# A change to a kernel

A Trainium2 kernel in raw Bass. Each change is traced through the code before it is run; then its result is given, and at the end why.

## The inputs

From the reference program:

~~~python
kernel_name = 'mk_adaln_d1_jaxref_r4_9dfe2f'
~~~

The reference program's inputs, by name, type and shape:

~~~text
L0_attn_x: float32 [4, 512, 512]
L0_attn_wq_down: float32 [512, 192]
L0_attn_wq_up: float32 [192, 2048]
L0_attn_wq_rope: float32 [192, 1024]
L0_attn_wkv_down: float32 [512, 128]
L0_attn_wk_up: float32 [128, 2048]
L0_attn_wv_up: float32 [128, 2048]
L0_attn_wk_rope: float32 [512, 64]
L0_attn_wo: float32 [2048, 512]
L0_ffn_router_w: float32 [16, 512]
L0_ffn_w_gate: float32 [16, 512, 352]
L0_ffn_w_up: float32 [16, 512, 352]
L0_ffn_w_down: float32 [16, 352, 512]
L0_ffn_sh_gate: float32 [512, 1408]
L0_ffn_sh_up: float32 [512, 1408]
L0_ffn_sh_down: float32 [1408, 512]
L0_ffn_sh_gate_w: float32 [512, 1]
L0_c: float32 [4, 512]
L0_wmod: float32 [512, 3072]
~~~

## The kernel

This version passes the check below. Parts that the changes do not touch are left out, as marked.

~~~python
from contextlib import ExitStack
import concourse.bass as bass
from concourse import mybir
F32 = mybir.dt.float32
F32R = mybir.dt.float32r
BF16 = mybir.dt.bfloat16
U32 = mybir.dt.uint32
I32 = mybir.dt.int32
ALU = mybir.AluOpType
ACT = mybir.ActivationFunctionType
AX = mybir.AxisListType
P = 128
B, L, H = 4, 512, 512
NH, HD, RD = 16, 128, 64
QR, KVR = 192, 128
E, TOPK, IM, ISH = 16, 4, 352, 1408
N = B * L
KC = H // P
TT = L // P
NT = N // P
QX = QR - P
SCALE = 1.0 / float(HD + RD) ** 0.5
# ... lines 23 to 25 left out
HG = 4
NG = NH // HG
# ... lines 28 to 30 left out
RW = E + 1
TS = 256
TILES = N * TOPK // TS + E
CHUNKS = TILES * TS // P
IC = [(0, 128), (128, 128), (256, 96)]
NI = len(IC)
WIDTH = [max(256, (i + 1) * P) for i in range(TT)]
def r32(ap):
    return ap.bitcast(F32)
# ... lines 40 to 43 left out
def hold(eng, sem, value, passed):
    eng.wait_ge(sem, value)
    eng.sem_inc(passed, 1)
def setup_block(nc, t, d):
    with ExitStack() as ctx:
        def sb(name, shape, dt=F32):
            return ctx.enter_context(nc.sbuf_tensor(name, shape, dt))
        def sem(name):
            return ctx.enter_context(nc.semaphore(name))
# ... lines 53 to 59 left out
        mod_rows = sb("mod_rows", [B, 4, H])
# ... lines 61 to 72 left out
        ps = ctx.enter_context(nc.psum_tensor("ps_setup", [P, 8, 512], F32))
# ... lines 74 to 80 left out
        wo_loaded = [sem(f"wo_loaded{quarter}") for quarter in range(NG)]
# ... lines 82 to 110 left out
        def load_wo(sp, quarter):
            first = quarter * HG
            sp.dma_start(wo[:, first % (2 * HG):first % (2 * HG) + HG, :],
                         d["wo"].rearrange("(h p) n -> p h n", p=HD)[:, first:first + HG, :]).then_inc(
                wo_loaded[quarter], 16)
        @block.sync
        def _(sp):
            sp.dma_start(c_row[:, :], d["c"]).then_inc(c_loaded, 16)
            sp.dma_start(t["ident"][:, :], d["ident"]).then_inc(consts_loaded, 16)
# ... lines 120 to 127 left out
            for h in range(NH):
# ... lines 129 to 131 left out
                sp.dma_start(r32(d["head_w"][h]), r32(head_w[:, h % 2, :, :].rearrange("p s c -> p (s c)"))).then_inc(
# ... lines 133 to 136 left out
            for par in range(2):
                sp.wait_ge(head_stored[par], 16 * NH // 2)
# ... lines 139 to 157 left out
        def _(act):
# ... lines 159 to 171 left out
            for dst, src, at, width in pieces:
                act.dma_start(down_raw[:, :, dst:dst + width], src[:, :, at:at + width]).then_inc(down_loaded, 16)
            act.dma_start(rw_row[0:E, :], d["router_w"]).then_inc(router_loaded, 16)
            act.dma_start(rw_row[E:RW, :], d["sh_gate_w"].rearrange("n a -> a n")).then_inc(router_loaded, 16)
            for name in ("rope_q", "rope_kc", "rope_ks"):
                act.dma_start(t[name][:, :], d[name]).then_inc(tables_loaded, 16)
            for h in range(NH):
# ... lines 179 to 182 left out
                nc.scalar.activation(head_w[:, h % 2, 2, :], ps[:, M_PS[h % 2], P:2 * P], ACT.Copy).then_inc(m_hi, 1)
                act.wait_ge(o_mm, h + 1)
                nc.scalar.activation(t["wo_hi"][:, h, :], ps[:, O_PS[h % 2], :], ACT.Copy).then_inc(o_hi, 1)
# ... lines 186 to 191 left out
            act.dma_start(d["mod_rows"], mod_rows[:, :, :]).then_inc(gates_stored, 16)
            act.wait_ge(gates_stored, 16)
        def turn(pe, h):
            if h % (NH // 2) == 0:
                pe.wait_ge(up_loaded[h // (NH // 2)], 64)
            if h >= 2:
                pe.wait_ge(turned_copied, h - 1)
            cols = slice(h * HD, (h + 1) * HD)
            bank = T_PS[h % 2]
            ident = t["ident"]
            nc.tensor.transpose(ps[:, bank, 0:P], wq_up[:, cols], ident[:, :])
            nc.tensor.transpose(ps[:, bank, P:P + QX], wq_up1[:, cols], ident[0:QX, 0:QX])
            nc.tensor.transpose(ps[:, bank, P + QX:2 * P], wq_up1[:, cols], ident[0:QX, 0:QX])
            nc.tensor.transpose(ps[:, bank, 2 * P:3 * P], wk_up[:, cols], ident[:, :])
            nc.tensor.transpose(ps[:, bank, 3 * P:4 * P], wv_up[:, cols], ident[:, :]).then_inc(turned, 1)
        @block.tensor
        def _(pe):
# ... lines 209 to 215 left out
            for h in range(NH):
# ... lines 217 to 226 left out
                if h % HG == 0:
                    pe.wait_ge(wo_loaded[h // HG], 16)
# ... lines 229 to 253 left out
        def split_products(dve, h):
            dve.wait_ge(m_hi, h + 1)
            nc.vector.tensor_tensor(head_w[:, h % 2, 1, :], ps[:, M_PS[h % 2], 0:P], r32(head_w[:, h % 2, 0, :]),
                                    ALU.subtract).then_inc(m_lo, 1)
            nc.vector.tensor_tensor(head_w[QX:P, h % 2, 2, :], ps[QX:P, M_PS[h % 2], P:2 * P],
                                    r32(head_w[QX:P, h % 2, 2, :]), ALU.subtract).then_inc(m_lo, 1)
            dve.wait_ge(rope_hi, h + 1)
            for half in range(2):
                out = slice(half * RD, (half + 1) * RD)
                nc.vector.tensor_tensor(head_w[QX:P, h % 2, 5, out], wqr1[QX:P, h * RD:(h + 1) * RD],
                                        r32(head_w[QX:P, h % 2, 5, out]), ALU.subtract).then_inc(rope1_lo, 1)
            dve.wait_ge(o_hi, h + 1)
            nc.vector.tensor_tensor(t["wo_lo"][:, h, :], ps[:, O_PS[h % 2], :], r32(t["wo_hi"][:, h, :]),
                                    ALU.subtract).then_inc(o_lo, 1)
        def take_mod(dve, j):
# ... lines 269 to 275 left out
            if kind < 2:
                nc.vector.tensor_scalar_add(mod_rows[:, 2 + kind, :], ps[0:B, C_PS, :], float(kind)).then_inc(
# ... lines 278 to 281 left out
            nc.vector.scalar_tensor_tensor(gate_abs[:, :], gate_row[:, :], -1.0, gate_row[:, :],
                                           ALU.mult, ALU.max).then_inc(gate_step, 1)
            nc.vector.tensor_scalar(gate_sgn[:, :], gate_row[:, :], 0.0, 2.0, ALU.is_ge,
                                    ALU.mult).then_inc(gate_step, 1)
# ... lines 286 to 288 left out
            nc.vector.scalar_tensor_tensor(mod_rows[:, half, :], gate_sgn[:, :], -1.0, gate_abs[:, :],
                                           ALU.add, ALU.mult).then_inc(gates_ready, 1)
        @block.vector
        def _(dve):
# ... lines 293 to 296 left out
            nc.vector.reciprocal(c_silu[:, :], c_silu[:, :]).then_inc(c_step, 1)
            dve.wait_ge(c_step, 2)
            nc.vector.tensor_tensor(c_silu[:, :], c_row[:, :], c_silu[:, :], ALU.mult).then_inc(c_step, 1)
            dve.wait_ge(consts_loaded, 32)
            nc.vector.tensor_copy(t["mask"][:, :], mask_f[:, :]).then_inc(mask_ready, 1)
            nc.vector.tensor_copy(t["ident_b"][:, :], t["ident"][:, :]).then_inc(mask_ready, 1)
# ... lines 303 to 305 left out
            for h in range(NH):
# ... lines 307 to 314 left out
                if h == NMOD + 1:
                    dve.wait_ge(router_mm, 1)
                    nc.vector.tensor_copy(t["router_T"][:, :, :].rearrange("p k e -> p (k e)"),
                                          ps[:, R_PS, 0:KC * RW]).then_inc(router_ready, 1)
# ... lines 319 to 322 left out
                if 2 <= h <= KC + 1:
                    dve.wait_ge(down_hi, h - 1)
                    nc.vector.tensor_tensor(t["down_lo"][:, h - 2, :], down_raw[:, h - 2, :],
                                            r32(t["down_hi"][:, h - 2, :]), ALU.subtract).then_inc(down_lo, 1)
            split_products(dve, NH - 1)
def attention_block(nc, t, d):
    with ExitStack() as ctx:
        def sb(name, shape, dt=F32):
            return ctx.enter_context(nc.sbuf_tensor(name, shape, dt))
        def sem(name):
            return ctx.enter_context(nc.semaphore(name))
# ... lines 334 to 339 stand in the diff
        stats = sb("stats", [P, TT, 6])
        mv = sb("mv", [P, TT, 2])
        std = sb("std", [P, TT])
        rstd = sb("rstd", [P, TT])
        mod_b = sb("mod_b", [P, 2 * KC])
# ... lines 345 to 349 left out
        kv_hi = sb("kv_hi", [P, L], F32R)
        kv_lo = sb("kv_lo", [P, L], F32R)
        kr_hi = sb("kr_hi", [P, L], F32R)
        kr_lo = sb("kr_lo", [P, L], F32R)
        v_hi = sb("v_hi", [P, TT, KVR], F32R)
# ... lines 355 to 360 stand in the diff
        qr_lo = sb("qr_lo", [P, 2, L], F32R)
        mx = sb("mx", [P, 2, TT])
        nmx = sb("nmx", [P, 2, TT])
        sums = sb("sums", [P, 2, TT])
        rsum = sb("rsum", [P, 2, TT])
        pt_hi = sb("pt_hi", [P, TT, L], F32R)
        pt_lo = sb("pt_lo", [P, TT, L], F32R)
        gated = sb("gated", [P, 2, H])
        ps = ctx.enter_context(nc.psum_tensor("ps_attn", [P, 8, 512], F32))
        QC, QRP, S0, PT, CT = 0, 1, 2, 6, 7
        PROJ = [0, 1, 6, 7, 2]
        x_loaded = sem("x_loaded")
        ga_loaded = sem("ga_loaded")
        head_loaded = [sem(f"head_loaded{par}") for par in range(2)]
        x1_stored = sem("x1_stored")
        h2_stored = sem("h2_stored")
        mod_loaded = sem("mod_loaded")
        scaled_ready = sem("scaled_ready")
# ... lines 379 to 384 stand in the diff
        normed_T = sem("normed_T")
        mod_ready = sem("mod_ready")
        full_ready = sem("full_ready")
        h_hi_ready = sem("h_hi_ready")
        h_lo_ready = sem("h_lo_ready")
        proj_mm = sem("proj_mm")
        lat_hi = sem("lat_hi")
        lat_lo = sem("lat_lo")
        kv_full_ready = sem("kv_full_ready")
        kr_parts = sem("kr_parts")
        kr_full_ready = sem("kr_full_ready")
# ... lines 396 to 402 stand in the diff
        qr_hi_ready = sem("qr_hi_ready")
        qr_lo_ready = sem("qr_lo_ready")
        qc_hi_ready = sem("qc_hi_ready")
        qc_lo_ready = sem("qc_lo_ready")
        scores_mm = sem("scores_mm")
        mx_ready = sem("mx_ready")
        nmx_ready = sem("nmx_ready")
        exp_done = sem("exp_done")
# ... lines 411 to 414 left out
        pt_lo_ready = sem("pt_lo_ready")
        ctx_mm = sem("ctx_mm")
        ctx_hi_ready = sem("ctx_hi_ready")
        ctx_lo_ready = sem("ctx_lo_ready")
        out_mm = sem("out_mm")
        gated_ready = sem("gated_ready")
# ... lines 421 to 427 stand in the diff
                for semaphore in seeded:
                    pool.sem_inc(semaphore, 1)
        def after(eng, semaphore, n):
            eng.wait_ge(semaphore, n + 1)
        block = ctx.enter_context(nc.Block())
        def steps(eng, b, step):
            step(b, 0, 0, first=True)
            with eng.Fori(0, NG - 1) as g:
                for j in range(1, HG + 1):
                    step(b, g * HG + j, j)
            for j in range(1, HG + 1):
                step(b, (NG - 1) * HG + j, j, last=(j >= HG - 1), tail=(j == HG))
        def at_head(b, k):
# ... lines 441 to 470 stand in the diff
                for part, ready, name in ((h_hi, h_hi_ready, "h2_hi"), (h_lo, h_lo_ready, "h2_lo")):
# ... lines 472 to 477 stand in the diff
        def _(pool):
# ... lines 479 to 485 stand in the diff
            def rope_low(b, k, par):
                n = at_head(b, k)
                pool.wait_ge(qr_hi_ready, n + 1)
                nc.gpsimd.tensor_tensor(qr_lo[:, par, :], qr_full[:, :], r32(qr_hi[:, par, :]),
                                        ALU.subtract).then_inc(qr_lo_ready, 1)
# ... lines 491 to 497 stand in the diff
                        nc.gpsimd.tensor_tensor(xt[:, tile, :], xt[:, tile, :], gated[:, tile % 2, :],
                                                ALU.add).then_inc(x_added, 1)
            with pool.Fori(0, B) as b:
                after(pool, h2_stored, b * 48)
                h_lows(b * 2)
                pool.wait_ge(kr_parts, b * 2 + 2)
                nc.gpsimd.tensor_tensor(full[:, 3, :], full[:, 1, :], full[:, 2, :], ALU.add).then_inc(
                    kr_full_ready, 1)
                pool.wait_ge(lat_hi, b * 5 + 5)
                nc.gpsimd.tensor_tensor(kr_lo[:, :], full[:, 3, :], r32(kr_hi[:, :]), ALU.subtract).then_inc(
                    kr_lo_ready, 1)
                rope_low(b, 0, 0)
# ... lines 510 to 526 stand in the diff
            def probs_high(b, k, i):
                done = at_head(b, k) * TT
                act.wait_ge(probs_T, done + (i + 1))
                if i == 0:
                    after(act, ctx_mm, at_head(b, k))
                nc.scalar.activation(pt_hi[:, 0:i + 1, i * P:(i + 1) * P],
                                     ps[:, PT, 0:(i + 1) * P].rearrange("p (k q) -> p k q", q=P),
                                     ACT.Copy).then_inc(pt_hi_ready, 1)
            def exps(b, k, par, i):
                act.wait_ge(nmx_ready, at_head(b, k) * TT + (i + 1))
                nc.scalar.activation(probs[:, par, i, 0:(i + 1) * P], ps[:, S0 + i, 0:(i + 1) * P], ACT.Exp,
                                     bias=nmx[:, par, i:i + 1], scale=SCALE,
                                     accum_out=sums[:, par, i:i + 1]).then_inc(exp_done, 1)
            def step(b, k, j, first=False, last=False, tail=False):
                for i in range(TT):
# ... lines 542 to 545 left out
                    if not tail:
                        exps(b, k, j % 2, i)
                if not first:
                    after(act, ctx_mm, at_head(b, k))
                    if j == 1:
# ... lines 551 to 558 stand in the diff
                act.wait_ge(v_T, b + 1)
                nc.scalar.activation(v_hi[:, :, :].rearrange("p t c -> p (t c)"), ps[:, 3, :], ACT.Copy).then_inc(
                    lat_hi, 1)
                act.wait_ge(kr_full_ready, b + 1)
# ... lines 563 to 578 stand in the diff
                for bank, slot, mm, free in ((QRP, 3, qr_mm, qr_full_ready), (QC, 0, qc_mm, qc_lo_ready)):
                    after(pe, free, n)
                    three(nc, ps[:, bank, :], head_w[:, par, slot, :], head_w[:, par, slot + 1, :], q0_hi[:, :],
                          q0_lo[:, :], True, False)
                    nc.tensor.matmul(ps[:, bank, :], head_w[:, par, slot + 2, :], q1_hi2[:, :], start=False,
# ... lines 584 to 586 left out
            def score(b, k, par, i, first):
                n = at_head(b, k)
                if i == 0:
                    after(pe, qc_lo_ready, n + 1)
                    after(pe, qr_lo_ready, n + 1)
                after(pe, exp_done, n * TT if first else n * TT + (i + 1 - TT))
                out = ps[:, S0 + i, 0:WIDTH[i]]
                q, keys = slice(i * P, (i + 1) * P), slice(0, WIDTH[i])
                three(nc, out, qc_hi[:, par, q], qc_lo[:, par, q], kv_hi[:, keys], kv_lo[:, keys], True, False)
                nc.tensor.matmul(ps[:, S0 + i, i * P:(i + 1) * P], t["ident_b"][:, :], t["mask"][:, :], start=False,
                                 stop=False, skip_group_check=True)
                three(nc, out, qr_hi[:, par, q], qr_lo[:, par, q], kr_hi[:, keys], kr_lo[:, keys], False,
                      True).then_inc(scores_mm, 1)
            def turn_probs(b, k, par, i, after_out=False):
                n = at_head(b, k)
                pe.wait_ge(probs_ready, n * TT + (i + 1))
                after(pe, pt_lo_ready, n * TT + i)
                if after_out:
                    after(pe, gated_ready, n)
                for c in range(i + 1):
                    last = nc.tensor.transpose(ps[:, PT, c * P:(c + 1) * P], probs[:, par, i, c * P:(c + 1) * P],
                                               t["ident"][:, :])
                last.then_inc(probs_T, 1)
            def context(b, k):
# ... lines 611 to 619 left out
                nc.tensor.matmul(ps[:, CT, :], v_lo[:, 0, :], pt_hi[:, 0, :], start=False,
                                 stop=True).then_inc(ctx_mm, 1)
            def project_out(b, k):
                n = at_head(b, k)
                after(pe, ctx_lo_ready, n)
                for tile in range(TT):
                    bank = PT + tile % 2
                    if tile >= 2:
                        after(pe, gated_ready, n - HG + (tile - 1))
                    for j in range(HG):
                        q = slice(tile * P, (tile + 1) * P)
                        head = bass.ds(k + (j - HG), 1) if not isinstance(k, int) else slice(k + j - HG, k + j - HG + 1)
# ... lines 632 to 634 left out
                        last = nc.tensor.matmul(ps[:, bank, :], ctx_lo[:, j, q], w_hi, start=False,
                                                stop=(j == HG - 1))
                    last.then_inc(out_mm, 1)
            def step(b, k, j, first=False, last=False, tail=False):
                for i in range(TT):
# ... lines 640 to 643 left out
                    if not tail:
                        score(b, k, j % 2, i, first)
                if not first:
                    context(b, k - 1)
                if j == HG:
# ... lines 649 to 655 stand in the diff
                    cols = slice(m * P, (m + 1) * P)
                    for c in range(KC):
                        last = three(nc, ps[:, bank, :], t["down_hi"][:, c, cols], t["down_lo"][:, c, cols],
                                     h_hi[:, c, :], h_lo[:, c, :], c == 0, c == KC - 1)
                    last.then_inc(proj_mm, 1)
                pe.wait_ge(kv_full_ready, b + 1)
                for i in range(TT):
                    last = nc.tensor.transpose(ps[:, 3, i * P:(i + 1) * P], full[:, 0, i * P:(i + 1) * P],
                                               t["ident"][:, :])
                last.then_inc(v_T, 1)
                pe.wait_ge(lat_lo, b * 4 + 2)
                queries(b, 0, 0)
# ... lines 668 to 675 stand in the diff
                    for c in range(KC):
# ... lines 677 to 704 stand in the diff
                        nc.vector.tensor_copy(full[:, c, :], ps[:, S0 + c, :]).then_inc(full_ready, 1)
# ... lines 706 to 711 stand in the diff
                n = at_head(b, k)
                dve.wait_ge(qr_mm, n + 1)
                after(dve, qr_lo_ready, n)
                nc.vector.tensor_tensor(qr_full[:, :], ps[:, QRP, :], t["rope_q"][:, :], ALU.mult).then_inc(
                    qr_full_ready, 1)
                after(dve, qr_full_ready, n + 1)
                nc.vector.tensor_copy(qr_hi[:, par, :], qr_full[:, :]).then_inc(qr_hi_ready, 1)
                dve.wait_ge(qc_hi_ready, n + 1)
                low(qc_lo[:, par, :], ps[:, QC, :], qc_hi[:, par, :], qc_lo_ready)
            def probs_low(b, k, i):
                dve.wait_ge(pt_hi_ready, at_head(b, k) * TT + (i + 1))
                out = (slice(None), slice(0, i + 1), slice(i * P, (i + 1) * P))
                low(pt_lo[out], ps[:, PT, 0:(i + 1) * P].rearrange("p (k q) -> p k q", q=P), pt_hi[out],
                    pt_lo_ready)
            def maxima(b, k, par, i):
                done = at_head(b, k) * TT
                dve.wait_ge(scores_mm, done + (i + 1))
                nc.vector.reduce_max(mx[:, par, i:i + 1], ps[:, S0 + i, 0:(i + 1) * P], AX.X).then_inc(mx_ready, 1)
                dve.wait_ge(mx_ready, done + (i + 1))
                nc.vector.tensor_scalar(nmx[:, par, i:i + 1], mx[:, par, i:i + 1], -SCALE, None,
                                        ALU.mult).then_inc(nmx_ready, 1)
            def normalize(b, k, par, i):
                done = at_head(b, k) * TT
                after(dve, exp_done, done + (i + 1))
                nc.vector.reciprocal(rsum[:, par, i:i + 1], sums[:, par, i:i + 1]).then_inc(rsum_ready, 1)
                dve.wait_ge(rsum_ready, done + (i + 1))
                nc.vector.tensor_scalar(probs[:, par, i, 0:(i + 1) * P], probs[:, par, i, 0:(i + 1) * P],
                                        rsum[:, par, i:i + 1], None, ALU.mult).then_inc(probs_ready, 1)
            def step(b, k, j, first=False, last=False, tail=False):
                for i in range(TT):
# ... lines 742 to 745 left out
                    if not tail:
# ... lines 747 to 749 left out
                if not tail:
                    normalize(b, k, j % 2, TT - 1)
                if not first:
                    dve.wait_ge(ctx_hi_ready, at_head(b, k))
                    low(ctx_lo[:, j - 1, :], ps[:, CT, :], ctx_hi[:, j - 1, :], ctx_lo_ready)
                if j == HG:
                    for tile in range(TT):
                        done = at_head(b, k) - HG + tile
                        after(dve, out_mm, done + 1)
                        if tile >= 2:
# ... lines 760 to 771 stand in the diff
                low(q1_lo[:, :], ps[0:QX, 1, :], q1_hi2[0:QX, :], lat_lo)
                dve.wait_ge(lat_hi, b * 5 + 3)
                nc.vector.tensor_copy(full[:, 0, :], ps[:, 6, :]).then_inc(kv_full_ready, 1)
                low(kv_lo[:, :], ps[:, 6, :], kv_hi[:, :], lat_lo)
                dve.wait_ge(proj_mm, b * 5 + 5)
                nc.vector.tensor_tensor(full[:, 1, :], ps[:, 7, :], t["rope_kc"][:, :], ALU.mult).then_inc(kr_parts, 1)
                nc.vector.tensor_tensor(full[:, 2, :], ps[:, 2, :], t["rope_ks"][:, :], ALU.mult).then_inc(kr_parts, 1)
                dve.wait_ge(lat_hi, b * 5 + 4)
# ... lines 780 to 792 stand in the diff
            return outer.enter_context(nc.sbuf_tensor(name, shape, dt))
        t = {"logits": sb("logits", [P, NT, RW])}
        with ExitStack() as attn:
# ... lines 796 to 804 stand in the diff
            sa("mod", [P, B, 2 * KC])
            sa("router_T", [P, KC, RW])
            sa("down_hi", [P, KC, DOWN], F32R)
            sa("down_lo", [P, KC, DOWN], F32R)
            sa("wo_hi", [P, NH, H], F32R)
            sa("wo_lo", [P, NH, H], F32R)
# ... lines 811 to 813 left out
def shape_constants():
# ... lines 815 to 818 left out
    return {
        "ident": np.eye(P, dtype=np.float32),
        "expert_ids": np.tile(np.arange(E, dtype=np.float32), (P, 1)),
        "before": np.tile(np.tril(np.ones((E, E), np.float32), -1).reshape(1, -1), (P, 1)),
# ... lines 823 to 828 left out
        "mask": np.triu(np.full((P, P), MASKED, np.float32), 1),
# ... lines 830 to 833 left out
def route_block(nc, t, d):
    with ExitStack() as ctx:
        def sb(name, shape, dt=F32):
            return ctx.enter_context(nc.sbuf_tensor(name, shape, dt))
        def sem(name):
            return ctx.enter_context(nc.semaphore(name))
        expert_ids = sb("expert_ids", [P, E])
        before = sb("before", [P, E, E])
# ... lines 842 to 867 left out
        ps = ctx.enter_context(nc.psum_tensor("ps_route", [P, 2, 512], F32))
# ... lines 869 to 893 left out
        def _(act):
            nc.scalar.activation(t["shared_weight"][:, :], t["logits"][:, :, E], ACT.Exp, scale=-1.0).then_inc(
# ... lines 896 to 906 left out
        def _(dve):
            done = [0]
            def step(ins):
                done[0] += 1
                ins.then_inc(step_done, 1)
                dve.wait_ge(step_done, done[0])
            def wide(ap, n=E):
                return ap.unsqueeze(2).to_broadcast([P, NT, n])
            logits = t["logits"][:, :, 0:E]
            step(nc.vector.tensor_reduce(top_logit[:, :], logits, AX.X, ALU.max))
            nc.vector.tensor_tensor(probs[:, :, :], logits, wide(top_logit[:, :]), ALU.subtract).then_inc(
# ... lines 918 to 940 left out
            nc.vector.tensor_tensor(member[:, :, :], member[:, :, :], chosen[:, 3, :, :], ALU.add).then_inc(
# ... lines 942 to 976 left out
def shared_block(nc, t, d):
    with ExitStack() as ctx:
        def sb(name, shape, dt=F32):
            return ctx.enter_context(nc.sbuf_tensor(name, shape, dt))
        def sem(name):
            return ctx.enter_context(nc.semaphore(name))
        acc = t["acc"]
        h_hi = sb("h2_hi", [P, KC, N], F32R)
        h_lo = sb("h2_lo", [P, KC, N], F32R)
# ... lines 986 to 995 left out
        ps = ctx.enter_context(nc.psum_tensor("ps_shared", [P, 8, 512], F32))
# ... lines 997 to 1011 left out
        def _(sp):
# ... lines 1013 to 1018 left out
            for part, name in ((h_hi, "h2_hi"), (h_lo, "h2_lo")):
                for b in range(B):
                    cols = slice(b * L, (b + 1) * L)
                    sp.dma_start(r32(part[:, :, cols]), r32(d[name][:, :, cols].rearrange("c p n -> p c n"))).then_inc(
# ... lines 1023 to 1026 left out
        def _(pool):
# ... lines 1028 to 1032 left out
            for s in range(NS):
# ... lines 1034 to 1040 left out
                nc.gpsimd.tensor_tensor(dn_lo[:, par, :, :], dn_raw[:, :, :], r32(dn_hi[:, par, :, :]),
                                        ALU.subtract).then_inc(w_lo_ready, 1)
                for tb in range(B):
                    for i, (_, rows) in enumerate(IC):
                        m = (s * B + tb) * NI + i
                        pool.wait_ge(act_hi_ready, m + 1)
                        nc.gpsimd.tensor_tensor(act_lo[0:rows, i, :], act_full[0:rows, m % 2, :],
                                                r32(act_hi[0:rows, i, :]), ALU.subtract).then_inc(act_lo_ready, 1)
# ... lines 1049 to 1052 left out
        def _(act):
            for m in range(NS * B * NI):
                i, (_, rows) = m % NI, IC[m % NI]
                act.wait_ge(up_mm, m + 1)
                nc.scalar.activation(silu[0:rows, m % 2, :], ps[0:rows, 2 * (m % 2), :], ACT.Silu).then_inc(
# ... lines 1058 to 1061 left out
                nc.scalar.activation(act_hi[0:rows, i, :], act_full[0:rows, m % 2, :], ACT.Copy).then_inc(
# ... lines 1063 to 1093 left out
        def _(dve):
            for s in range(NS):
# ... lines 1096 to 1103 left out
                for tb in range(B):
                    for i, (_, rows) in enumerate(IC):
# ... lines 1106 to 1109 left out
                        nc.vector.tensor_tensor(act_full[0:rows, m % 2, :], silu[0:rows, m % 2, :],
                                                ps[0:rows, 2 * (m % 2) + 1, :], ALU.mult).then_inc(act_full_ready, 1)
                    for i in range(TT):
                        tile = tb * TT + i
                        done = s * B * TT + tile
                        dve.wait_ge(down_mm, done + 1)
                        weight = t["shared_weight"][:, tile:tile + 1]
                        if s == 0:
                            nc.vector.tensor_scalar(acc[:, tile, :], ps[:, Y + i, :], weight, None,
                                                    ALU.mult).then_inc(y_added, 1)
                        else:
                            dve.wait_ge(y_added, done - B * TT + 1)
                            nc.vector.scalar_tensor_tensor(acc[:, tile, :], ps[:, Y + i, :], weight, acc[:, tile, :],
                                                           ALU.mult, ALU.add).then_inc(y_added, 1)
def routed_block(nc, t, d):
    with ExitStack() as ctx:
        def sb(name, shape, dt=F32):
            return ctx.enter_context(nc.sbuf_tensor(name, shape, dt))
        def sem(name):
            return ctx.enter_context(nc.semaphore(name))
        S = TS // P
        table = sb("table_in", [P, 2 * CHUNKS], I32)
        ident = sb("ident_moe", [P, P])
# ... lines 1133 to 1135 left out
        h_hi = sb("h_tile_hi", [P, KC, TS], F32R)
        h_lo = sb("h_tile_lo", [P, KC, TS], F32R)
# ... lines 1138 to 1148 left out
        ps = ctx.enter_context(nc.psum_tensor("ps_routed", [P, 8, 512], F32))
# ... lines 1150 to 1161 left out
        h_hi_ready = sem("h_tile_hi_ready")
        h_lo_ready = sem("h_tile_lo_ready")
# ... lines 1164 to 1170 left out
        passed = {name: sem(f"passed2_{name}") for name in ("sp", "pool")}
        seeded = (gu_lo_ready, dn_lo_ready, turned, h_lo_ready, act_full_ready, act_lo_ready, down_mm,
                  y_ready, *y_stored)
        with nc.Block() as seeds:
            @seeds.gpsimd
            def _(pool):
                for semaphore in seeded:
                    pool.sem_inc(semaphore, 2)
        def after(eng, semaphore, n):
            eng.wait_ge(semaphore, n + 2)
# ... lines 1181 to 1190 left out
        def _(sp):
            sp.dma_start(table[:, :], d["table"].rearrange("(p c) a -> p (c a)", p=P)).then_inc(table_loaded, 16)
            sp.dma_start(ident[:, :], d["ident"]).then_inc(table_loaded, 16)
# ... lines 1194 to 1204 left out
        def _(pool):
            def gather(j, par):
# ... lines 1207 to 1212 left out
                for s in range(S):
                    nc.gpsimd.indirect_dma_start(
                        rows_in[:, par, s, :], None, d["h2_rows"],
                        bass.IndirectOffsetOnAxis(ap=index[:, par, 2 * s:2 * s + 1], axis=0)).then_inc(gathered[par], 16)
            def gu_low(j, par, c):
                pool.wait_ge(gu_hi_ready, j * KC + (c + 1))
                ins = nc.gpsimd.tensor_tensor(gu_lo[:, par, c, :], gu_raw[:, par, c, :], r32(gu_hi[:, par, c, :]),
                                              ALU.subtract)
                if c == KC - 1:
                    ins.then_inc(gu_lo_ready, 1)
            def act_low(j, i):
                rows = IC[i][1]
                pool.wait_ge(act_hi_ready, j * NI + (i + 1))
                nc.gpsimd.tensor_tensor(act_lo[0:rows, i, :], act_full[0:rows, i, :], r32(act_hi[0:rows, i, :]),
                                        ALU.subtract).then_inc(act_lo_ready, 1)
# ... lines 1228 to 1242 left out
        def _(act):
            def h_high(j):
                for half in range(2):
                    act.wait_ge(turned, j + (1 + 2))
                    nc.scalar.activation(h_hi[:, 2 * half:2 * half + 2, :].rearrange("p c n -> p (c n)"),
                                         ps[:, T + half, :], ACT.Copy).then_inc(h_hi_ready, 1)
            def body(j, par, ending=False, last=False):
                for i, (_, rows) in enumerate(IC):
                    act.wait_ge(up_mm, j * NI + (i + 1))
                    nc.scalar.activation(silu[0:rows, i % 2, :], ps[0:rows, U + i, 0:TS], ACT.Silu).then_inc(
                        silu_ready, 1)
                    act.wait_ge(act_full_ready, j * NI + (i + 1 + 2))
                    nc.scalar.activation(act_hi[0:rows, i, :], act_full[0:rows, i, :], ACT.Copy).then_inc(
# ... lines 1256 to 1275 left out
        def _(pe):
            def turn(j, par):
                pe.wait_ge(gathered[par], of_parity(j, par, 16 * S))
                after(pe, h_lo_ready, (j - 1) * 2 + 2)
                for c in range(KC):
                    for s in range(S):
                        at = (c % 2) * TS + s * P
                        last = nc.tensor.transpose(ps[:, T + c // 2, at:at + P],
                                                   rows_in[:, par, s, c * P:(c + 1) * P], ident[:, :])
                last.then_inc(turned, 1)
# ... lines 1286 to 1311 left out
        def _(dve):
# ... lines 1313 to 1317 left out
            def dn_low(j, par):
                dve.wait_ge(dn_hi_ready, j + 1)
                nc.vector.tensor_tensor(dn_lo[:, par, :, :], dn_raw[:, par, :, :], r32(dn_hi[:, par, :, :]),
                                        ALU.subtract).then_inc(dn_lo_ready, 1)
            def h_low(j):
                for half in range(2):
                    dve.wait_ge(h_hi_ready, j * 2 + (half + 1))
                    out = (slice(None), slice(2 * half, 2 * half + 2))
                    nc.vector.tensor_tensor(h_lo[out].rearrange("p c n -> p (c n)"), ps[:, T + half, :],
                                            r32(h_hi[out].rearrange("p c n -> p (c n)")),
                                            ALU.subtract).then_inc(h_lo_ready, 1)
            def activate(j, i):
                rows = IC[i][1]
                dve.wait_ge(silu_ready, j * NI + (i + 1))
                after(dve, act_lo_ready, (j - 1) * NI + (i + 1)) if not isinstance(j, int) or j else None
                nc.vector.tensor_tensor(act_full[0:rows, i, :], silu[0:rows, i % 2, :], ps[0:rows, U + i, TS:2 * TS],
                                        ALU.mult).then_inc(act_full_ready, 1)
# ... lines 1335 to 1358 left out
def combine_block(nc, t, d):
    with ExitStack() as ctx:
        def sb(name, shape, dt=F32):
            return ctx.enter_context(nc.sbuf_tensor(name, shape, dt))
        def sem(name):
            return ctx.enter_context(nc.semaphore(name))
        R = 4
# ... lines 1366 to 1377 left out
        def _(sp):
            for b in range(B):
                sp.dma_start(gb[:, b, :], d["mod_rows"][b:b + 1, 1, :].to_broadcast([P, H])).then_inc(loaded[b], 16)
# ... lines 1381 to 1386 left out
        def _(pool):
            for i in range(NT):
                if i >= R:
                    pool.wait_ge(summed, 5 * (i - R) + 3)
                for k in range(TOPK):
                    nc.gpsimd.indirect_dma_start(
                        yk[:, i % R, k, :], None, d["y"],
                        bass.IndirectOffsetOnAxis(ap=t["slot"][:, i, k:k + 1], axis=0)).then_inc(y_in[i % R], 16)
# ... lines 1395 to 1413 left out
        def sb(name, shape, dt=F32):
            t[name] = ctx.enter_context(nc.sbuf_tensor(name, shape, dt))
# ... lines 1416 to 1467 left out
~~~

## The check

Each version is built for the chip and then run in the instruction-level simulator with its race detector on. The run must end, and the outputs must be finite and agree with the reference within bounds. A version can fail by a data race, a semaphore race, a deadlock, NaN or inf, wrong values, a read of memory that it has not written, or a refusal by the build. The simulator fills memory that was never written with NaN and refuses most reads of bytes that still belong to an earlier tile. The race detector takes semaphore waits and drains, with what follows from them, as order. Queue order serves between TensorE's matmuls and transposes, except in the row-tile case below; on another engine it does not order a compute instruction's write after an earlier compute instruction's read, whatever the distance. It also counts as data races, when nothing orders them, two engines on one PSUM bank and 32-partition quadrant, reads included; two matmuls from different row tiles of one tiling mode into one bank and quadrant; and two Pool instructions in which different Q7 cores both read or both write the same 16 partitions, the cores being counted from each operand's start partition. A wait on an engine's compute instruction covers its earlier compute instructions. Most reads of SBUF or PSUM bytes last written under another tensor's name are refused, padding included.

## Change 1, to the kernel above

~~~diff
--- before.py
+++ after.py
@@ -334,6 +334,7 @@
         xt = sb("xt", [P, TT, H])
         probs = sb("probs", [P, 2, TT, L])
         normed, full = probs[:, 1, :, :], probs[:, 0, :, :]
+        xn = sb("xn", [P, TT, H])
         ctx_hi = sb("ctx_hi", [P, HG, L], F32R)
         ctx_lo = sb("ctx_lo", [P, HG, L], F32R)
         h_hi, h_lo = ctx_hi, ctx_lo
@@ -355,6 +356,7 @@
         v_lo = sb("v_lo", [P, TT, KVR], F32R)
         head_w = sb("head_w_in", [P, 2, SLOTS, P], F32R)
         qc_hi = sb("qc_hi", [P, 2, L], F32R)
+        mod2 = r32(qc_hi[:, :, :])
         qc_lo = sb("qc_lo", [P, 2, L], F32R)
         qr_full = sb("qr_full", [P, L])
         qr_hi = sb("qr_hi", [P, 2, L], F32R)
@@ -379,6 +381,7 @@
         rows_ready = sem("rows_ready")
         stats_ready = sem("stats_ready")
         mv_ready = sem("mv_ready")
+        xn_loaded = sem("xn_loaded")
         std_ready = sem("std_ready")
         rstd_ready = sem("rstd_ready")
         normed_ready = sem("normed_ready")
@@ -396,7 +399,7 @@
         kr_lo_ready = sem("kr_lo_ready")
         v_T = sem("v_T")
         zeros_ready = sem("zeros_ready")
-        passed = {name: sem(f"passed_{name}") for name in ("sp", "pool", "dve")}
+        passed = {name: sem(f"passed_{name}") for name in ("sp", "pool", "dve", "act")}
         qr_mm = sem("qr_mm")
         qc_mm = sem("qc_mm")
         qr_full_ready = sem("qr_full_ready")
@@ -421,7 +424,7 @@
         x_added = sem("x_added")
         logits_mm = sem("logits_mm")
         logits_ready = sem("logits_ready")
-        seeded = (x1_stored, normed_ready, gated_ready, qc_mm, h2_stored, qr_full_ready, qc_lo_ready, exp_done, pt_lo_ready, ctx_lo_ready, logits_ready, h_lo_ready, qr_lo_ready, ctx_mm, out_mm)
+        seeded = (x1_stored, gated_ready, qc_mm, h2_stored, qr_full_ready, qc_lo_ready, exp_done, pt_lo_ready, ctx_lo_ready, logits_ready, logits_mm, h_lo_ready, qr_lo_ready, ctx_mm, out_mm)
         with nc.Block() as seeds:
             @seeds.gpsimd
             def _(pool):
@@ -441,30 +444,33 @@
             return b * NH + k
         @block.sync
         def _(sp):
-            with sp.Fori(0, B) as b:
-                hold(sp, x1_stored, 1 + b * 16, passed["sp"])
-                hold(sp, normed_ready, 1 + b * (2 * TT), passed["sp"])
-                sp.dma_start(xt[:, :, :], d["x"][bass.ds(b, 1)].rearrange("a (t p) n -> p (a t) n", p=P)).then_inc(
-                    x_loaded, 16)
+            def batch(b, last=False):
                 hold(sp, gated_ready, 1 + b * (NG * TT), passed["sp"])
                 sp.dma_start(ga_b[:, :], d["mod_rows"][bass.ds(b, 1), 0, :].to_broadcast([P, H])).then_inc(ga_loaded, 16)
                 for h in range(2):
                     hold(sp, qc_mm, 1 + at_head(b, 0), passed["sp"])
                     sp.dma_start(r32(head_w[:, h, :, :].rearrange("p s c -> p (s c)")),
                                  r32(d["head_w"][h])).then_inc(head_loaded[h], 16)
+                hold(sp, x1_stored, 1 + b * 16, passed["sp"])
+                sp.dma_start(xt[:, :, :], d["x"][bass.ds(b, 1)].rearrange("a (t p) n -> p (a t) n", p=P)).then_inc(
+                    x_loaded, 16)
                 with sp.Fori(1, NH // 2) as pair:
                     for h in range(2):
                         hold(sp, qc_mm, 1 + at_head(b, pair * 2 + (h - 1)), passed["sp"])
                         sp.dma_start(r32(head_w[:, h, :, :].rearrange("p s c -> p (s c)")),
                                      r32(d["head_w"][bass.ds(pair * 2 + h, 1)].rearrange("a p s -> (a p) s"))
                                      ).then_inc(head_loaded[h], 16)
+                if not last:
+                    hold(sp, normed_T, b * (2 * KC) + KC, passed["sp"])
+                    sp.dma_start(xn[:, :, :], d["x"][bass.ds(b + 1, 1)].rearrange("a (t p) n -> p (a t) n", p=P)
+                                 ).then_inc(xn_loaded, 16)
+                hold(sp, scores_mm, b * (NH * TT) + NH * TT, passed["sp"])
+                for row in range(2):
+                    sp.dma_start(mod2[:, row, :], d["mod_rows"][bass.ds(b, 1), 2 + row, :].to_broadcast([P, H])
+                                 ).then_inc(mod_loaded, 16)
                 hold(sp, x_added, b * (NG * TT) + NG * TT, passed["sp"])
                 sp.dma_start(d["x1"][bass.ds(b, 1)].rearrange("a (t p) n -> p (a t) n", p=P),
                              xt[:, :, :]).then_inc(x1_stored, 16)
-                sp.dma_start(gated[:, 0, :], d["mod_rows"][bass.ds(b, 1), 2, :].to_broadcast([P, H])).then_inc(
-                    mod_loaded, 16)
-                sp.dma_start(gated[:, 1, :], d["mod_rows"][bass.ds(b, 1), 3, :].to_broadcast([P, H])).then_inc(
-                    mod_loaded, 16)
                 hold(sp, rows_ready, b * TT + TT, passed["sp"])
                 sp.dma_start(d["h2_rows"][bass.ds(b * L, L)].rearrange("(t p) n -> p t n", p=P),
                              normed[:, :, :]).then_inc(h2_stored, 16)
@@ -472,6 +478,10 @@
                     hold(sp, ready, (ready is h_lo_ready) + b * (2 * KC) + 2 * KC, passed["sp"])
                     sp.dma_start(r32(d[name][:, :, bass.ds(b * L, L)].rearrange("c p n -> p c n")),
                                  r32(part[:, :, :])).then_inc(h2_stored, 16)
+            sp.dma_start(xn[:, :, :], d["x"][0].rearrange("(t p) n -> p t n", p=P)).then_inc(xn_loaded, 16)
+            with sp.Fori(0, B - 1) as b:
+                batch(b)
+            batch(B - 1, last=True)
             after(sp, x1_stored, 16 * B)
             after(sp, h2_stored, 48 * B)
         @block.gpsimd
@@ -479,7 +489,7 @@
             nc.gpsimd.memset(r32(pt_hi[:, TT - 1, (TT - 2) * P:(TT - 1) * P]), 0.0).then_inc(zeros_ready, 1)
             nc.gpsimd.memset(r32(pt_lo[:, TT - 1, (TT - 2) * P:(TT - 1) * P]), 0.0).then_inc(zeros_ready, 1)
             def h_lows(r):
-                for c in range(KC):
+                for c in range(1, KC, 2):
                     pool.wait_ge(h_hi_ready, r * KC + (c + 1))
                     nc.gpsimd.tensor_tensor(h_lo[:, c, :], full[:, c, :], r32(h_hi[:, c, :]),
                                             ALU.subtract).then_inc(h_lo_ready, 1)
@@ -491,7 +501,7 @@
             def step(b, k, j, first=False, last=False, tail=False):
                 if not last:
                     rope_low(b, k + 1, (j + 1) % 2)
-                if j == HG:
+                if j == HG and not tail:
                     for tile in range(TT):
                         done = at_head(b, k) - HG + tile
                         after(pool, gated_ready, done + 1)
@@ -510,17 +520,21 @@
                 steps(pool, b, step)
                 for i in range(TT):
                     pool.wait_ge(scaled_ready, b * TT + (i + 1))
-                    nc.gpsimd.tensor_tensor(normed[:, i, :], normed[:, i, :], gated[:, 0, :], ALU.add).then_inc(
+                    nc.gpsimd.tensor_tensor(normed[:, i, :], normed[:, i, :], mod2[:, 0, :], ALU.add).then_inc(
                         rows_ready, 1)
                 h_lows(b * 2 + 1)
         @block.scalar
         def _(act):
-            def norm(r):
-                act.wait_ge(mv_ready, r * TT + TT)
-                nc.scalar.activation(std[:, :], mv[:, :, 1], ACT.Sqrt, bias=t["eps"][:, :]).then_inc(std_ready, 1)
+            def deviations(r):
+                for i in range(TT):
+                    act.wait_ge(mv_ready, r * TT + (i + 1))
+                    nc.scalar.activation(std[:, i:i + 1], mv[:, i, 1:2], ACT.Sqrt, bias=t["eps"][:, :]).then_inc(
+                        std_ready, 1)
+            def h_highs(r, second):
                 for c in range(KC):
-                    act.wait_ge(full_ready, r * KC + (c + 1))
-                    nc.scalar.activation(h_hi[:, c, :], full[:, c, :], ACT.Copy).then_inc(h_hi_ready, 1)
+                    act.wait_ge(normed_T if second else full_ready, r * KC + (c + 1))
+                    nc.scalar.activation(h_hi[:, c, :], ps[:, S0 + c, :] if second else full[:, c, :],
+                                         ACT.Copy).then_inc(h_hi_ready, 1)
             def query_high(b, k, par):
                 after(act, qc_mm, at_head(b, k) + 1)
                 nc.scalar.activation(qc_hi[:, par, :], ps[:, QC, :], ACT.Copy).then_inc(qc_hi_ready, 1)
@@ -551,8 +565,9 @@
                         after(act, out_mm, at_head(b, k) - 1)
                     nc.scalar.activation(ctx_hi[:, j - 1, :], ps[:, CT, :], ACT.Copy).then_inc(ctx_hi_ready, 1)
             with act.Fori(0, B) as b:
+                deviations(b * 2)
                 after(act, h2_stored, b * 48)
-                norm(b * 2)
+                h_highs(b * 2, False)
                 for m, (out, bank) in enumerate(((q0_hi[:, :], 0), (q1_hi2[:, :], 1), (kv_hi[:, :], 6))):
                     act.wait_ge(proj_mm, b * 5 + (m + 1))
                     nc.scalar.activation(out, ps[:, bank, :], ACT.Copy).then_inc(lat_hi, 1)
@@ -563,16 +578,19 @@
                 nc.scalar.activation(kr_hi[:, :], full[:, 3, :], ACT.Copy).then_inc(lat_hi, 1)
                 query_high(b, 0, 0)
                 steps(act, b, step)
-                norm(b * 2 + 1)
+                deviations(b * 2 + 1)
+                h_highs(b * 2 + 1, True)
+                hold(act, logits_mm, 1 + b + 1, passed["act"])
+                nc.scalar.activation(t["logits"][:, bass.ds(b * TT, TT), :].rearrange("p t e -> p (t e)"),
+                                     ps[:, PT, 0:TT * RW], ACT.Copy).then_inc(logits_ready, 1)
         @block.tensor
         def _(pe):
-            def turn_normed(r):
-                after(pe, normed_ready, r * TT + TT)
+            def turn(rows, i):
                 for c in range(KC):
-                    for i in range(TT):
-                        last = nc.tensor.transpose(ps[:, S0 + c, i * P:(i + 1) * P], normed[:, i, c * P:(c + 1) * P],
-                                                   t["ident"][:, :])
-                    last.then_inc(normed_T, 1)
+                    ins = nc.tensor.transpose(ps[:, S0 + c, i * P:(i + 1) * P], rows[:, i, c * P:(c + 1) * P],
+                                              t["ident"][:, :])
+                    if i == TT - 1:
+                        ins.then_inc(normed_T, 1)
             def queries(b, k, par):
                 n = at_head(b, k)
                 pe.wait_ge(head_loaded[par], n * 8 + (16 - 8 * par))
@@ -649,7 +667,9 @@
                     project_out(b, k)
             pe.wait_ge(zeros_ready, 2)
             with pe.Fori(0, B) as b:
-                turn_normed(b * 2)
+                for i in range(TT):
+                    pe.wait_ge(normed_ready, b * (2 * TT) + (i + 1))
+                    turn(xn, i)
                 after(pe, h_lo_ready, b * (2 * KC) + KC)
                 after(pe, logits_ready, b)
                 for m, bank in enumerate(PROJ):
@@ -668,8 +688,9 @@
                 pe.wait_ge(lat_lo, b * 4 + 4)
                 pe.wait_ge(kr_lo_ready, b + 1)
                 steps(pe, b, step)
-                pe.wait_ge(rows_ready, b * TT + TT)
-                turn_normed(b * 2 + 1)
+                for i in range(TT):
+                    pe.wait_ge(rows_ready, b * TT + (i + 1))
+                    turn(normed, i)
                 pe.wait_ge(full_ready, b * (2 * KC) + 2 * KC)
                 after(pe, gated_ready, b * (NG * TT) + NG * TT)
                 for i in range(TT):
@@ -677,28 +698,25 @@
                         last = nc.tensor.matmul(ps[:, PT, i * RW:(i + 1) * RW], full[:, c, i * P:(i + 1) * P],
                                                 t["router_T"][:, c, :], start=(c == 0), stop=(c == KC - 1))
                 last.then_inc(logits_mm, 1)
+                pe.wait_ge(h_hi_ready, b * (2 * KC) + 2 * KC)
         @block.vector
         def _(dve):
-            def norm(b, r, second):
-                for i in range(TT):
-                    nc.vector.bn_stats(stats[:, i, :], xt[:, i, :]).then_inc(stats_ready, 1)
-                for i in range(TT):
-                    hold(dve, stats_ready, r * TT + (i + 1), passed["dve"])
-                    nc.vector.bn_aggr(mv[:, i, :], stats[:, i, :]).then_inc(mv_ready, 1)
-                dve.wait_ge(std_ready, r + 1)
-                nc.vector.reciprocal(rstd[:, :], std[:, :]).then_inc(rstd_ready, 1)
-                dve.wait_ge(rstd_ready, r + 1)
-                dve.wait_ge(mv_ready, r * TT + TT)
-                for i in range(TT):
-                    nc.vector.tensor_scalar(normed[:, i, :], xt[:, i, :], mv[:, i, 0:1], rstd[:, i:i + 1],
-                                            ALU.subtract, ALU.mult).then_inc(normed_ready, 1)
+            def statistics(src, n, i):
+                nc.vector.bn_stats(stats[:, i, :], src[:, i, :]).then_inc(stats_ready, 1)
+                hold(dve, stats_ready, n + (i + 1), passed["dve"])
+                nc.vector.bn_aggr(mv[:, i, :], stats[:, i, :]).then_inc(mv_ready, 1)
+            def normalize_rows(out, src, n, i):
+                dve.wait_ge(std_ready, n + (i + 1))
+                nc.vector.reciprocal(rstd[:, i:i + 1], std[:, i:i + 1]).then_inc(rstd_ready, 1)
+                dve.wait_ge(rstd_ready, n + (i + 1))
+                nc.vector.tensor_scalar(out[:, i, :], src[:, i, :], mv[:, i, 0:1], rstd[:, i:i + 1],
+                                        ALU.subtract, ALU.mult).then_inc(normed_ready, 1)
+            def h_low(r, c):
+                dve.wait_ge(h_hi_ready, r * KC + (c + 1))
+                nc.vector.tensor_tensor(h_lo[:, c, :], full[:, c, :], r32(h_hi[:, c, :]), ALU.subtract).then_inc(
+                    h_lo_ready, 1)
+            def take_turned(r, second):
                 after(dve, h_lo_ready, r * KC)
-                if second:
-                    dve.wait_ge(mod_loaded, b * 32 + 32)
-                    for i in range(TT):
-                        dve.wait_ge(normed_ready, r * TT + (i + 1 + 1))
-                        nc.vector.tensor_tensor(normed[:, i, :], normed[:, i, :], gated[:, 1, :], ALU.mult).then_inc(
-                            scaled_ready, 1)
                 for c in range(KC):
                     dve.wait_ge(normed_T, r * KC + (c + 1))
                     if second:
@@ -706,6 +724,21 @@
                     else:
                         nc.vector.tensor_scalar(full[:, c, :], ps[:, S0 + c, :], mod_b[:, KC + c:KC + c + 1],
                                                 mod_b[:, c:c + 1], ALU.mult, ALU.add).then_inc(full_ready, 1)
+                    if c % 2 == 1:
+                        h_low(r, c - 1)
+            def finish_rows(b, tile):
+                n, done = (b * 2 + 1) * TT, (b * NH + NH) - HG + tile
+                after(dve, gated_ready, done + 1)
+                nc.vector.tensor_tensor(xt[:, tile, :], xt[:, tile, :], gated[:, tile % 2, :], ALU.add).then_inc(
+                    x_added, 1)
+                dve.wait_ge(x_added, done + 1)
+                statistics(xt, n, tile)
+                normalize_rows(normed, xt, n, tile)
+                if tile == 0:
+                    dve.wait_ge(mod_loaded, b * 32 + 32)
+                dve.wait_ge(normed_ready, n + (tile + 1))
+                nc.vector.tensor_tensor(normed[:, tile, :], normed[:, tile, :], mod2[:, 1, :], ALU.mult).then_inc(
+                    scaled_ready, 1)
             def low(out, bank, hi, ready):
                 nc.vector.tensor_tensor(out, bank, r32(hi), ALU.subtract).then_inc(ready, 1)
             def query_rope(b, k, par):
@@ -760,12 +793,20 @@
                             dve.wait_ge(x_added, done - 1)
                         nc.vector.tensor_tensor(gated[:, tile % 2, :], ps[:, PT + tile % 2, :], ga_b[:, :],
                                                 ALU.mult).then_inc(gated_ready, 1)
+                        if tail:
+                            finish_rows(b, tile)
             with dve.Fori(0, B) as b:
                 nc.vector.tensor_copy(mod_b[:, :], t["mod"][:, bass.ds(b, 1), :].rearrange("p a k -> p (a k)")
                                       ).then_inc(mod_ready, 1)
                 dve.wait_ge(mod_ready, b + 1)
-                dve.wait_ge(x_loaded, b * 16 + 16)
-                norm(b, b * 2, False)
+                dve.wait_ge(xn_loaded, b * 16 + 16)
+                for i in range(TT):
+                    statistics(xn, b * (2 * TT), i)
+                for i in range(TT):
+                    normalize_rows(xn, xn, b * (2 * TT), i)
+                after(dve, logits_mm, b)
+                after(dve, h2_stored, b * 48)
+                take_turned(b * 2, False)
                 dve.wait_ge(lat_hi, b * 5 + 1)
                 low(q0_lo[:, :], ps[:, 0, :], q0_hi[:, :], lat_lo)
                 dve.wait_ge(lat_hi, b * 5 + 2)
@@ -780,13 +821,10 @@
                 low(v_lo[:, :, :].rearrange("p t c -> p (t c)"), ps[:, 3, :], v_hi[:, :, :].rearrange("p t c -> p (t c)"),
                     lat_lo)
                 dve.wait_ge(ga_loaded, b * 16 + 16)
+                dve.wait_ge(x_loaded, b * 16 + 16)
                 query_rope(b, 0, 0)
                 steps(dve, b, step)
-                dve.wait_ge(x_added, b * (NG * TT) + NG * TT)
-                norm(b, b * 2 + 1, True)
-                dve.wait_ge(logits_mm, b + 1)
-                nc.vector.tensor_copy(t["logits"][:, bass.ds(b * TT, TT), :].rearrange("p t e -> p (t e)"),
-                                      ps[:, PT, 0:TT * RW]).then_inc(logits_ready, 1)
+                take_turned(b * 2 + 1, True)
 def block_kernel(nc, d):
     with ExitStack() as outer:
         def sb(name, shape, dt=F32):
@@ -796,9 +834,9 @@
             def sa(name, shape, dt=F32):
                 t[name] = attn.enter_context(nc.sbuf_tensor(name, shape, dt))
             sa("ident", [P, P])
+            sa("eps", [P, 1])
             sa("ident_b", [P, P], BF16)
             sa("mask", [P, P], BF16)
-            sa("eps", [P, 1])
             sa("rope_q", [P, L])
             sa("rope_kc", [P, L])
             sa("rope_ks", [P, L])
~~~

### Trace

**1. Diff, hunk by hunk.**
- `xn` [P,TT,H] F32 is added in SBUF. `mod2` views `qc_hi` as F32. Semaphore `xn_loaded` and a `passed["act"]` are added.
- `seeded` drops `normed_ready` and gains `logits_mm`.
- SP: `batch(b)` runs in `Fori(0, B-1)` plus a last call. `xn` is prefetched after `normed_T`, and mod rows go to `mod2` after `scores_mm`.
- Pool: `h_lows` takes only odd c, the adds skip the tail, and the shift operand becomes `mod2[:, 0]`.
- ACT: per-tile `deviations`, `h_highs` (second round from PSUM S0+c), and the logits copy moved here.
- PE: `turn(rows, i)` per tile, with an extra wait on `h_hi_ready`.
- DVE: `statistics`, `normalize_rows`, `h_low` for even c, `take_turned`, and `finish_rows` at the tail.
- `eps` moves ahead of `ident_b`.

**2. Does `xn` fit?** Bytes per partition, taking DOWN = 640 from the five P-wide column chunks and SLOTS = 6 from slots 0 to 5.
- `t`: logits 1088, ident 512, eps 4, ident_b and mask 512, ropes 6144, mod 128, router_T 272, down 20480, wo 65536. Sum 94676.
- Attention: xt 8192, probs 16384, xn 8192, ctx 16384, statistics and mod_b 192, five left-out names at 2048 = 10240 (assumed), kv and kr 8192, v 4096, head_w 6144, qc 8192, qr_full 2048, qr 8192, small 128, pt 16384, gated 4096. Sum 117056.
- Total 211732 against about 208 KiB. About 1.2 KiB remains. It fits on these figures, with lines 345 to 349 unseen.

**3. Does SP stall?** Trip b=0: `gated_ready` 1, `qc_mm` 1 and `x1_stored` 1 are all seeds. The pairs follow `qc_mm`. `normed_T` 4 is met by the first turn, because the 4th increment comes with i=3, c=3. `scores_mm` 64 is 16 heads × 4. Middle trip b=1: `normed_T` 12, `scores_mm` 128. Last trip: no prefetch. The prefetch into `xn` overwrites rows that PE has finished reading, since a wait on a TensorE instruction covers earlier ones, and DVE's in-place writes precede through `pe.wait_ge(normed_ready, ...)`. No stall appears here.

**4. Is `mod2` safe over `qc_hi`?** Both halves belong to one tensor, so no other name is involved. `scores_mm` at 64(b+1) means every score has read `qc_hi`. DVE's `low(qc_lo...)` read came before, through `qc_lo_ready`. DVE waits for `mod_loaded` b*32+32, the full count of both DMAs, and Pool follows through `scaled_ready`. The next `query_high` follows `qc_mm`, issued after PE's `rows_ready` waits. Both directions are ordered.

**5. Tail adds on DVE: is `xt` ordered after Pool's group-3 add?** Pool runs that add at k=12 and `rope_low(b,14)` afterwards at k=13. DVE's `query_rope` for head 15 has `after(dve, qr_lo_ready, n)`, which covers the low of head 14 and so the adds. `done` at b=0 is 12+tile, and `wait_ge(x_added, 13)` needs Pool's 12 plus DVE's one. No other increments can meet it, because Pool's next add needs the next batch.

**6. Does `h_lo_ready`, now fed by two engines, misfire?** Every wait asks for a whole round: PE 1+8b+4, DVE 1+4r, SP 1+8b+8. No later round can start before these totals, so the mixed increments cannot stand in for each other.

**7. First round, deadlock?** ACT runs `deviations(0)`: `mv_ready` 1..4 come from DVE's statistics, and `std_ready` 1..4 release `normalize_rows`. PE turns with `normed_ready` 1..4. DVE writes `full` c=0 and c=1 from PSUM, then `h_low(0,0)` needs `h_hi_ready` 1, which ACT gives after `full_ready` 1. Here ACT reads `full`, in SBUF, so PSUM banks 2 to 5 have one reader. The round completes.

**8. Tail order.** DVE `finish_rows` tile 0 waits for `std_ready` 5, from ACT's `deviations(1)` after its tail step, whose `ctx_mm` comes before `out_mm`. It writes `normed` = `probs[:,1]` after `out_mm`, when PE has finished with head 15's probabilities. Pool adds the shift, and PE turns tile by tile behind `rows_ready` 1..4. The cycle is free.

**9. Second round: who reads banks S0+c?** PE signals `normed_T` r*KC+c+1 = 5, 6, 7, 8 at b=0. ACT's `h_highs(1, True)` does `act.wait_ge(normed_T, 4+c+1)` and then reads `ps[:, S0 + c, :]`. DVE's `take_turned(1, True)` does `dve.wait_ge(normed_T, 4+c+1)` and then `nc.vector.tensor_copy(full[:, c, :], ps[:, S0 + c, :])`. For c=0, both are released by the same value 5 and both read bank 2 on all 128 partitions.

Does anything put one before the other? ACT's queue before this holds only `deviations(1)`, which waits for `mv_ready` 8, given by DVE well before its copy. In second mode `full_ready` is no longer consulted by ACT. DVE's only wait on ACT here is `h_low(r, c-1)` at odd c, which comes after its copies of banks 2 and 3. The opening `after(dve, h_lo_ready, r*KC)` concerns round 0. So bank 2 is read by ACT and DVE with no order either way, and bank 3 likewise: DVE's c=1 copy precedes the `h_hi_ready` wait.

The Trainium skill's PSUM page says two engines on one bank and quadrant collide, a ScalarE read against a VectorE read included, with wrong data. The check counts it as a data race.

**10. Remaining places.** ACT's logits copy waits for `logits_mm` 1+b+1 against a seed of 1, and the next trip's `take_turned` has `after(dve, logits_mm, b)` before rewriting `full`, while PE waits for `logits_ready` before PROJ touches bank 6. `eps` stays 4-byte aligned and leaves the BF16 tensors aligned.

**11. Weighing.** Build and first round look sound, the space being close. The unordered ACT and DVE reads of banks 2 and 3 occur in batch 0's second norm on every schedule, since the order is missing by construction. The forecast is a data race by PSUM bank conflict.

Verdict before the run: it fails with a data race (chance of passing: 4 in 100).

### Result

The version failed with a data race.

~~~text
PsumBankConflict: PSUM bank conflict (core 0): Activation READ(ps_attn) and the earlier DVE READ(ps_attn) both use PSUM bank 2, partitions 0-31, and nothing orders them: the earlier instruction is DVE instruction #581 and engine Activation is only synchronized with DVE instructions through #580.
Prior Instruction I-3657 : DVE TensorCopy wait:S[normed_T]>=R[DVE_tmp_3586] out=[dt.float32@probs_set:[[4096, 128], [1, 512]]] in=[dt.float32@ps_attn_set+1024:[[4096, 128], [1, 512]]]  update:S[full_ready]++1
Current Instruction I-1678 : ACT Activation wait:S[normed_T]>=R[Activation_tmp_1661] out=[dt.float32r@ctx_hi_set:[[2048, 128], [1, 512]]] in=[dt.float32@ps_attn_set+1024:[[4096, 128], [1, 512]], 0, 1, 0] func=ActivationFunctionType.Copy  update:S[h_hi_ready]++1
~~~

## Trying a fix

Step 9 found this: DVE #581 (I-3657) and ACT I-1678, both waiting only on `normed_T`, read bank 2. Making ACT wait for `full_ready` separates the reads and, unlike the reverse order, also puts DVE's and Pool's low parts after the copies into `full`.

~~~diff
--- before.py
+++ after.py
@@ -533,5 +533,5 @@
             def h_highs(r, second):
                 for c in range(KC):
-                    act.wait_ge(normed_T if second else full_ready, r * KC + (c + 1))
+                    act.wait_ge(full_ready, r * KC + (c + 1))
                     nc.scalar.activation(h_hi[:, c, :], ps[:, S0 + c, :] if second else full[:, c, :],
                                          ACT.Copy).then_inc(h_hi_ready, 1)
~~~

Each ACT read of a bank now follows DVE's finished copy of it, and `h_hi_ready` again implies that `full` is written. DVE copies c=0 and c=1 before it first waits for `h_hi_ready`, so no cycle arises. PE still waits for `h_hi_ready` before it refills the banks. No count or space changes; the main risk is a later fault in batch 1 that this one hid. Chance of passing: 85 in 100.

The patched version passed the check.

The run confirms that waiting for `full_ready` closes the race in the simulator; the patched version was not run on a chip. The patch cures the fault: each ACT read of a bank now follows DVE's copy, for all four banks. ACT still reads PSUM there, but gives up its start straight from `normed_T` and the overlap with that copy. That the reverse order would leave Pool unordered was not tested.

## Why change 1 failed

The check and the Trainium skill's PSUM page ask for an order between two engines on one bank and quadrant, even when both read. Before the change only DVE read these banks here; ACT read `full` after `full_ready`. A chip would be harmed too when the reads overlap: the page measured ScalarE-read with VectorE-read raising `PSUM_COLLISION`, with mostly wrong data for readers. This kernel on a chip is not run.

The trace in hindsight. The trace's forecast was right, by the reported cause, and step 9 decided it. Step 9 is incomplete: it names banks 2 and 3, but 4 and 5 are unordered as well. DVE's c=2 copy follows only the wait for `h_hi_ready` r*KC+1, which covers ACT's c=0 read, and its c=3 copy precedes `h_low(r, 2)`.

The trace also missed that Pool's `h_lows` in the second round reads `full` after `h_hi_ready` alone, which then no longer implied DVE's copy. No run reported that; the patched wait restores the order.

The next batch's `turn(xn, i)` writes bank 5, which ACT still reads in the patched version, but `pe.wait_ge(h_hi_ready, ...)` is not the only order there. PE's wait for `normed_ready` follows DVE's wait for `std_ready`, which the next batch's `deviations` gives from ACT's queue after that read.

The result settles that the build accepts the sizes. Step 2's sums recount to 211732 of about 212,800 bytes, about 1,100 left, but rest on guessed DOWN, SLOTS and five left-out tensors. The patched version keeps the prefetch, `mod2` and the tail work of steps 3 to 8, so these pass the simulator.

To carry over. When a change gives an engine a new access to PSUM, as when a read moves from an SBUF copy back to its PSUM source, list every other engine that reads or writes that bank in the same 32-partition quadrant and find the wait that orders each pair, because a shared wait on the producer puts both readers after it but does not order them against each other.
